# Modulated state-space layers followed by a routed mixture-of-experts feed-forward

A Trainium2 kernel in raw Bass, and a series of changes to it. Each change is traced through the code, then its result is given.

Thirty-two steps, four layers for each of eight batch rows, run as a software pipeline in which `body` handles step `k`, step `j = k - 1` and step `k - 2` together. In each step `cum` holds running sums of log decays, which are split into three parts and copied by DMA into `PC` and `P4`; the tensor engine forms their differences in PSUM and the scalar engine exponentiates them into `E`. Rows 24 to 31 of each 32-row slice of `PC` and `nselb` add -1e30 where a target token lies in an earlier 16-token block than its source. After the steps, tokens are routed to experts by scatter, multiplied tile by tile and returned. Each engine has its own instruction stream, and explicit counting semaphores order all of them.

## The inputs

The reference program's inputs, by name, type and shape:

~~~text
L0_attn_x: float32 [8, 512, 128]
L0_attn_W_in: float32 [4, 128, 776]
L0_attn_conv_w: float32 [4, 512, 4]
L0_attn_conv_b: float32 [4, 512]
L0_attn_dt_bias: float32 [4, 8]
L0_attn_A_log: float32 [4, 8]
L0_attn_D: float32 [4, 8]
L0_attn_gate_norm_w: float32 [4, 256]
L0_attn_W_out: float32 [4, 256, 128]
L0_attn_block_norm_w: float32 [4, 128]
L0_attn_final_norm_w: float32 [128]
L0_ffn_norm_weight: float32 [128]
L0_ffn_router_w: float32 [8, 128]
L0_ffn_sw1: float32 [128, 512]
L0_ffn_sb1: float32 [512]
L0_ffn_sw2: float32 [512, 128]
L0_ffn_sb2: float32 [128]
L0_ffn_ew1: float32 [8, 128, 512]
L0_ffn_eb1: float32 [8, 512]
L0_ffn_ew2: float32 [8, 512, 128]
L0_ffn_eb2: float32 [8, 128]
L0_c: float32 [8, 128]
L0_wmod: float32 [128, 768]
~~~

## The kernel

This version passes the check below. Parts that the changes do not touch are left out, as marked.

~~~python
import concourse.bass as bass
from concourse import mybir
from contextlib import ExitStack
F32 = mybir.dt.float32
BF16 = mybir.dt.bfloat16
F32R = mybir.dt.float32r
ACT = mybir.ActivationFunctionType
ALU = mybir.AluOpType
AX = mybir.AxisListType
P = 128
NB, L, DM = 8, 512, 128
NL, DI, NH, HD, DS = 4, 256, 8, 32, 128
CH = 128
NC = L // CH
NE, HE = 8, 512
STEPS = NL * NB
EXPLN = "natural_log_exp_and_others"
C_WDT, C_BNW, C_CW, C_CB, C_DTB, C_NA, C_D, C_GW = 0, 32, 33, 49, 53, 54, 55, 57
NPAR = 60
NX = NE + 1
HT = HE // P
F_B1, F_B2, F_NW, F_FW, F_RW = 0, NX * HT, NX * HT + NX, NX * HT + NX + 1, NX * HT + NX + 2
NPAR2 = F_RW + NE
K_ID, K_MASK, K_SEL, K_SELX = 0, 128, 640, 1664
K_SELD, K_M1, K_M2, K_EPS5, K_EPS8, K_TRI = 1920, 1952, 1953, 1954, 1955, 1956
NCST = K_TRI + 64
W_COL = [DI, DI + P, 2 * DI, 2 * DI + DS, 0, P]
X0, X1, TB, TC = 0, 1, 2, 3
SILU_TURN = [3, 4, 1, 5]
I32 = mybir.dt.int32
CAP = NB * L
SLOTS = NE * CAP
TW = 512
NT = 2 * NB * L // TW + NE - 1
ROW = DM + 2
PAD = 1 << 20
WR = 2 * HE + 8
XD = 6
TURN_BANK = [4, 6, 7, 4]
def wait(eng, sem, value):
    if isinstance(value, int) and value <= 0:
        return
    eng.wait_ge(sem, value)
def build(nc, x, w_in, w_out, par, cst, c_t, wmod, par2, w1, w2, out):
    ctx = ExitStack()
    with ctx:
        scope = [ctx]
        def sb(name, cols, dt=F32, parts=P):
            return scope[0].enter_context(nc.sbuf_tensor(name, [parts, cols], dt))
        def sem(name):
            return ctx.enter_context(nc.semaphore(name))
        bank = [ctx.enter_context(nc.psum_tensor(f"bank{i}", [P, 512], F32)) for i in range(8)]
        h = sb("h", NB * L)
        xT = sb("xT", NB * L)
        PAR = sb("PAR", NL * NPAR)
        CST = sb("CST", NCST)
        MOD = sb("MOD", 48)
        ident = CST[:, K_ID:K_ID + P]
        eps5, eps8 = CST[:, K_EPS5:K_EPS5 + 1], CST[:, K_EPS8:K_EPS8 + 1]
        mean128 = sb("mean128", P)
        mean256 = sb("mean256", P)
# ... lines 62 to 67 left out
        RW = sb("RW", HE)
        WS = sb("WS", 2 * HE, F32R)
        SW = [sb(f"SW{w}", 2 * HE, F32R) for w in range(2)]
        PADT = sb("PADT", 8 * ROW)
        WD = nc.dram_tensor("WD", [2 * NE * P, WR], F32, kind="Internal").ap()
        XS = nc.dram_tensor("XS", [SLOTS, ROW], F32, kind="Internal").ap()
        RS = nc.dram_tensor("RS", [2 * NB * L, DM], F32, kind="Internal").ap()
# ... lines 75 to 90 left out
        WA = [sb(f"WA{t}", P) for t in range(6)]
        WDT = sb("WDT", 32)
# ... lines 93 to 106 left out
        E = [sb(f"E{g}", 512) for g in range(2)]
        M = [sb(f"M{i}", 512) for i in range(4)]
        S = [None] + [sb(f"S{c}", DI) for c in range(1, NC)]
# ... lines 110 to 113 left out
        WO = sb("WO", 2 * DM)
# ... lines 115 to 129 left out
        IDX = [sb(f"IDX{i}", 8, I32) for i in range(2)]
# ... lines 131 to 134 left out
        TM = sb("TM", 2 * NT, I32)
        W1B = [sb(f"W1B{i}", WR, F32R) for i in range(2)]
        W2B = [sb(f"W2B{i}", WR, F32R) for i in range(2)]
        XR = [sb(f"XR{i}", 4 * ROW) for i in range(XD)]
        y = [sb(f"y{i}", L) for i in range(2)]
        DG, gbB = sb("DG", NB * DM), sb("gbB", NB * DM)
        RA = [sb(f"RA{b}", L) for b in range(NB)]
        RB = [sb(f"RB{b}", L) for b in range(NB)]
        def first_bank(n):
            return bank[0 if n == 0 else 5]
        def second_bank(n):
            return bank[0 if n == 0 else 6]
        def down_bank(q):
            return bank[4 if q < NB else 4 + q % 2]
        def own_set(n):
            return 0 if n == 0 else 1
        s_x = [sem(f"x{q}_in") for q in range(4)]
        s_cst, s_par, s_mod = sem("cst_in"), sem("par_in"), sem("mod_in")
        const_v, const_p = sem("const_v"), sem("const_p")
        bn_v, rstd_a, xn_v, xt_mm, xt_ev = sem("bn_v"), sem("rstd_a"), sem("xn_v"), sem("xt_mm"), sem("xt_ev")
        xr_mm = sem("xr_mm")
        cs_a, mod_mm, mod_v = sem("cs_a"), sem("mod_mm"), sem("mod_v")
        wa = [sem(f"wa{t}") for t in range(6)]
        zc_a, dec_a = sem("zc_a"), sem("dec_a")
        tap_v = [sem(f"tap{t}_v") for t in range(4)]
        s_wo, p4_in = sem("wo_in"), sem("p4_in")
        wdt_a, hup, sqh_a, ms_mm, rb_a, hn_v = sem("wdt_a"), sem("hup"), sem("sqh_a"), sem("ms_mm"), sem("rb_a"), sem("hn_v")
        dt_mm, pj_mm, silu_a, dtc_v, dta_a, tr_mm = sem("dt_mm"), sem("pj_mm"), sem("silu_a"), sem("dtc_v"), sem("dta_a"), sem("tr_mm")
        up_a, da_a, part_p, step_p = sem("up_a"), sem("da_a"), sem("part_p"), sem("step_p")
        g_v, below_p = sem("g_v"), sem("below_p")
        g_mm, t_mm, t_ev, d_mm, e_a, m_v, y_mm = sem("g_mm"), sem("t_mm"), sem("t_ev"), sem("d_mm"), sem("e_a"), sem("m_v"), sem("y_mm")
        px_p, st_mm, s_v, e2_mm, e2_a, yi_mm = sem("px_p"), sem("st_mm"), sem("s_v"), sem("e2_mm"), sem("e2_a"), sem("yi_mm")
        fin_v, fin_p, wos_a = sem("fin_v"), sem("fin_p"), sem("wos_a")
        sq_a, ss_mm, ry_a, out_mm, o_v = sem("sq_a"), sem("ss_mm"), sem("ry_a"), sem("out_mm"), sem("o_v")
        s_ffw, s_out = sem("ffw_in"), sem("out_done")
        setup_v = sem("setup_v")
        raw_in, split_p, unit_out, pad_out = [sem(n) for n in ("raw_in", "split_p", "unit_out", "pad_out")]
        padt_p, iota_p = sem("padt_p"), sem("iota_p")
        s1_a, s1_v, fms_mm, mean_mm = sem("s1_a"), sem("s1_v"), sem("fms_mm"), sem("mean_mm")
        s2_a, var_mm, nrm_v, mod2_v, msm_mm = sem("s2_a"), sem("var_mm"), sem("nrm_v"), sem("mod2_v"), sem("msm_mm")
        n_v, nh_a, nl_v, lg_mm, ex_a = [sem(n) for n in ("n_v", "nh_a", "nl_v", "lg_mm", "ex_a")]
        tx_mm, stage_a, dest_p, rt_v, pos_mm = [sem(n) for n in ("tx_mm", "stage_a", "dest_p", "rt_v", "pos_mm")]
# ... lines 177 to 207 left out
        def scattered(eng, n):
            for c in range(8):
                wait(eng, xs_out[c], 16 * n)
        def returned(eng, i):
            for c in range(4):
                wait(eng, rs_out[4 * (i % 2) + c], 16 * (i // 2 + 1))
        block = ctx.enter_context(nc.Block())
        @block.sync
        def _(sp):
            def rows(src, at, n):
                return src[bass.ds(at, P * n)].rearrange("(p n) -> p n", n=n)
            def load_input(q):
                sp.dma_start(xin[:, q * 1024:(q + 1) * 1024].rearrange("p (n d) -> p n d", d=DM),
                             x[q * 1024:(q + 1) * 1024, :].rearrange("(n p) d -> p n d", p=P)).then_inc(s_x[q], 16)
            load_input(0)
            sp.dma_start(CST[:, :], cst).then_inc(s_cst, 16)
            sp.dma_start(cT[:, :], c_t).then_inc(s_mod, 16)
            sp.dma_start(wm[:, :], wmod).then_inc(s_mod, 16)
# ... lines 226 to 237 left out
            def body(k, A, B, C, N, W=None):
# ... lines 239 to 246 left out
                    wait(sp, wos_a, 2 * j)
                    sp.dma_start(WO_raw[:, :], rows(w_out, at_j, 2 * DM)).then_inc(s_wo, 16)
                if N:
                    at = [sp.snap((k + 1) // NB * (6 * P * P) + t * P * P) for t in range(6)]
                for t in range(6):
                    if N:
                        wait(sp, pj_mm, 6 * k + t + 1)
                        sp.dma_start(WA[t][:, :], rows(w_in, at[t], P)).then_inc(wa[t], 16)
                if A:
                    if B:
                        wait(sp, d_mm, 8 * k)
                    wait(sp, part_p, 4 * k + 4)
                    if not B:
                        wait(sp, const_v, 10)
                    for c in range(NC):
                        q = 32 * c
                        sp.dma_start(PC[q:q + 24, :], p2[q:q + 24, :]).then_inc(p4_in, 16)
                    for c in range(1, NC):
                        sp.dma_start(P4[:, c * CH:(c + 1) * CH], p2[32 * c:32 * c + 32, :]).then_inc(p4_in, 16)
                if W == "up" or W == "down":
                    first = sp.snap((k - 3) * P)
                    wait(sp, split_p, 2 * k)
                    sp.dma_start(WD[bass.ds(first, P), 0:2 * HE], WS[:, :].bitcast(F32)).then_inc(unit_out, 16)
                    sp.wait_ge(padt_p, 2)
                    for half in range(2):
                        slot = sp.snap((k - 3) * 2048 + half * 1024)
                        sp.dma_start(XS[bass.ds(slot, 1024), :].rearrange("(p n) d -> p (n d)", p=P),
                                     PADT[:, :]).then_inc(pad_out, 16)
            steps_with_weights(sp, body)
            def load_slots(i):
                row = sp.value_load(TM[0:1, i:i + 1], min_val=0, max_val=SLOTS - TW)
                if i >= XD:
                    returned(sp, i - XD)
                sp.dma_start(XR[i % XD][:, :], XS[bass.ds(row, TW), :].rearrange("(p n) d -> p (n d)", p=P)).then_inc(xr_in[i % XD], 16)
            def load_up(i):
                unit = sp.value_load(TM[0:1, NT + i:NT + i + 1], min_val=0, max_val=(NE - 1) * P)
                if i >= 2:
                    wait(sp, r_a, HT * (NB + i - 1))
                sp.dma_start(W1B[i % 2][:, 0:2 * HE + HT].bitcast(F32), WD[bass.ds(unit, P), 0:2 * HE + HT]).then_inc(w1_in[i % 2], 16)
            def load_down(i):
                unit = sp.value_load(TM[0:1, NT + i:NT + i + 1], min_val=0, max_val=(NE - 1) * P)
                if i >= 2:
                    wait(sp, es_a, NB + i - 1)
                sp.dma_start(W2B[i % 2][:, 0:2 * HE + 1].bitcast(F32), WD[bass.ds(unit + NE * P, P), 0:2 * HE + 1]).then_inc(w2_in[i % 2], 16)
# ... lines 291 to 318 left out
        def _(pe):
# ... lines 320 to 334 left out
            def turn_input(b, odd):
                wait(pe, xn_v, b + 1)
                wait(pe, hup, b - 1)
                for n in range(4):
                    ins = nc.tensor.transpose(bank[2 + 4 * odd][:, n * P:(n + 1) * P], xn[odd][:, n * P:(n + 1) * P], ident)
                ins.then_inc(xt_mm, 1)
            for b in range(4):
                turn_input(b, b % 2)
            pe.wait_ge(const_v, 2)
            pe.wait_ge(sqh_a, 1)
            mm(bank[0][:, :], mean128[:, :], sqh[:, :], start=True, stop=True).then_inc(ms_mm, 1)
# ... lines 346 to 355 left out
            def mean(n):
                wait(pe, s1_v, 3 * n + 2)
                wait(pe, s1_a, 3 * n + 2)
                mm(first_bank(n)[:, :], mean128[:, :], xT[:, n * L:(n + 1) * L], start=True, stop=True).then_inc(mean_mm, 1)
            def variance(n):
                wait(pe, s2_a, 6 * n + 1)
                wait(pe, ex_a, n)
                if n == 0:
                    wait(pe, s1_v, 3)
                mm(second_bank(n)[:, :], mean128[:, :], sqf[own_set(n)][:, :], start=True, stop=True).then_inc(var_mm, 1)
            def square_mean_of_m(n):
                wait(pe, s2_a, 6 * n + 4)
                mm(second_bank(n)[:, :], mean128[:, :], sqf[own_set(n)][:, :], start=True, stop=True).then_inc(msm_mm, 1)
            def logits(n):
                wait(pe, n_v, n + 1)
                for c in range(4):
                    ins = mm(second_bank(n)[:, 8 * c:8 * c + 8], nT[n % 2][:, c * P:(c + 1) * P], PAR2[:, F_RW:F_RW + NE],
                             start=True, stop=True)
                ins.then_inc(lg_mm, 1)
            def body(k, A, B, C, N):
# ... lines 376 to 388 left out
                def project(t):
                    wait(pe, wa[t], 16 * (k + 1))
                    wait(pe, tap_v[t - 2], 4 * (k + 1))
                    mm(bank[t % 2][:, :], WA[t][:, :], hn[:, :], start=True, stop=True).then_inc(pj_mm, 1)
# ... lines 393 to 417 left out
                        wait(pe, t_ev, 4 * j + 1)
                    for n, t in enumerate((X0, X1, TB)):
                        ins = nc.tensor.transpose(bank[TURN_BANK[c]][:, n * P:(n + 1) * P],
                                                  xbc[t][:, c * CH:(c + 1) * CH], ident)
                    ins.then_inc(t_mm, 1)
                def decays(n):
                    pair, g = 2 * (n // 2), n % 2
                    for b in range(2):
                        if n:
                            wait(pe, e_a, 8 * j + 2 * n + b - 1)
                        else:
                            if b == 0:
                                wait(pe, p4_in, 112 * (j + 1))
                            wait(pe, fin_v, 4 * j - 1 + b)
                        q = 32 * (pair + b)
                        mm(bank[2 + b][:, :], PC[q:q + 32, :], nselb[q:q + 32, g * 512:(g + 1) * 512],
                           start=True, stop=False, tile_position=(q, 0))
                    for n4 in range(4):
                        hh = 4 * g + n4
                        for b in range(2):
                            q = 32 * (pair + b)
                            ins = mm(bank[2 + b][:, n4 * P:(n4 + 1) * P], selb[q:q + 32, hh * P:(hh + 1) * P],
                                     PC[q:q + 32, :], start=False, stop=(n4 == 3), tile_position=(q, 0))
                            if n4 == 3:
                                ins.then_inc(d_mm, 1)
                def within(c):
# ... lines 444 to 448 left out
                    elif c == 0:
                        wait(pe, t_ev, 4 * j + 3)
                    for hh in range(NH):
                        q = 32 * (hh % 4)
                        ins = mm(bank[6 + hh // 4][q:q + 32, c * CH:(c + 1) * CH], dtx[c][:, hh * HD:(hh + 1) * HD],
# ... lines 454 to 456 left out
                if B:
                    decays(0)
                    wait(pe, silu_a, 6 * j + 6)
                    wait(pe, s_v, 5 * j)
                    for c in range(NC):
                        cs = slice(c * CH, (c + 1) * CH)
                        ins = mm(bank[5][:, cs], xbc[TB][:, cs], xbc[TC][:, cs], start=True, stop=True)
# ... lines 464 to 538 left out
                if B:
                    wait(pe, s_v, 5 * j + 5)
                    for t in range(2):
                        wait(pe, e_a, 8 * j + 7 + t)
                        for c in range(1, NC):
                            cs = slice(c * CH, (c + 1) * CH)
                            ins = mm(bank[2 + t][:, cs], S[c][:, t * P:(t + 1) * P], xbc[TC][:, cs], start=True, stop=True)
                        ins.then_inc(yi_mm, 1)
                if B and not A:
                    logits(0)
            def project_early(n, t):
                wait(pe, wa[t], 16 * (n + 1))
                wait(pe, hn_v, n + 1)
                mm(bank[t][:, :], WA[t][:, :], hn[:, :], start=True, stop=True).then_inc(pj_mm, 1)
            pe.wait_ge(rb_a, 1)
            pe.wait_ge(xt_ev, NB)
            project_early(0, 0)
            project_early(0, 1)
            pe.wait_ge(const_v, 10)
            pe.wait_ge(hup, NB)
            def up(q, t, w, xh, xl):
                wait(pe, r_a, HT * (q - 1) + t + 1)
                hi, lo = w[:, t * P:(t + 1) * P], w[:, HE + t * P:HE + (t + 1) * P]
                mm(bank[t][:, :], hi, xh, start=True, stop=False)
                mm(bank[t][:, :], lo, xh, start=False, stop=False)
                mm(bank[t][:, :], hi, xl, start=False, stop=True).then_inc(u_mm, 1)
            def down(q, t, w):
                if t == 0:
                    wait(pe, es_a, q if q <= NB else q - 1)
                dst = down_bank(q)
                hi, lo = w[:, t * P:(t + 1) * P], w[:, HE + t * P:HE + (t + 1) * P]
# ... lines 570 to 638 left out
            def turn_result(i):
                wait(pe, es_a, NB + i + 1)
                wait(pe, y_v, i)
                for c in range(4):
                    ins = nc.tensor.transpose(bank[6][:, c * P:(c + 1) * P], es[:, c * P:(c + 1) * P], ident)
                ins.then_inc(yt_mm, 1)
# ... lines 645 to 678 left out
        def _(act):
# ... lines 680 to 687 left out
            def take_input(first, last):
                with act.Fori(first, last) as i:
                    for odd in range(2):
                        b = 2 * i + odd
                        act.wait_ge(xr_mm, b + 1)
                        f(xT[:, bass.ds(act.snap(b * L), L)], bank[2 * odd + 1][:, :], ACT.Copy).then_inc(xt_ev, 1)
# ... lines 694 to 699 left out
            def modulate_input(b, odd):
                act.wait_ge(xt_mm, b + 1)
                f(h[:, bass.ds(act.snap(b * L), L)], bank[2 + 4 * odd][:, :], ACT.Identity, scale=MOD[:, bass.ds(b + 8, 1)],
                  bias=MOD[:, bass.ds(b, 1)]).then_inc(hup, 1)
            def norm_square(n):
                wait(act, dt_mm, n)
                f(WDT[:, :], PAR[:, bass.ds(n // NB * NPAR + C_WDT, 32)], ACT.Copy).then_inc(wdt_a, 1)
                wait(act, hup, n + 1)
                wait(act, ms_mm, n)
                f(sqh[:, :], h[:, bass.ds(n % NB * L, L)], ACT.Square).then_inc(sqh_a, 1)
            def norm_log(n):
                wait(act, ms_mm, n + 1)
                f(lnm[:, :], bank[0][:, :], ACT.Ln, bias=eps5).then_inc(rb_a, 1)
            def norm_root(n):
                wait(act, rb_a, 2 * n + 1)
                wait(act, hn_v, n)
                f(rB[:, :], lnm[:, :], ACT.Exp, scale=-0.5).then_inc(rb_a, 1)
# ... lines 717 to 759 left out
            def square_m(n):
                wait(act, mod2_v, n + 1)
                wait(act, var_mm, n + 1)
                f(sqf[own_set(n)][:, :], nT[n % 2][:, :], ACT.Square).then_inc(s2_a, 1)
# ... lines 764 to 770 left out
            def halve(n):
                wait(act, n_v, n + 1)
                wait(act, u_mm, HT * (n - 1))
                f(nH[:, (n % 2) * L:(n % 2 + 1) * L], nT[n % 2][:, :], ACT.Copy).then_inc(nh_a, 1)
            def exp_logits(n):
                wait(act, lg_mm, n + 1)
                wait(act, rt_v, 20 * (n - 1) + 1)
                f(pr[:, :], second_bank(n)[:, 0:32], ACT.Exp, scale=-1.0).then_inc(ex_a, 1)
            def body(k, A, B, C, N):
                j, i2 = k - 1, k - 2
                def decay_exp(i):
                    wait(act, d_mm, 8 * j + i + 1)
                    wait(act, m_v, 8 * j + i - 1)
                    f(E[i % 2][:, :], bank[2 + i % 2][:, :], ACT.Exp).then_inc(e_a, 1)
                def row_exp(t):
                    wait(act, e2_mm, 2 * j + 1 + t)
                    if t == 0:
                        wait(act, fin_v, 4 * j)
                    f(E2[t][:, :], bank[4][:, 128:512], ACT.Exp).then_inc(e2_a, 1)
                def tap(t):
                    wait(act, pj_mm, 6 * k + t + 1)
                    wait(act, silu_a, 6 * (k - 1) + SILU_TURN[t] + 1)
                    f(cv[t][:, :], bank[t % 2][:, :], ACT.Identity, scale=PAR[:, bass.ds(pk + C_CW + 4 * t + 3, 1)],
                      bias=PAR[:, bass.ds(pk + C_CB + t, 1)]).then_inc(tap_v[t], 1)
# ... lines 795 to 809 left out
                if A:
                    wait(act, dta_a, 5 * k + 1)
                    f(ex[:, :], ax[:, :], ACT.Exp, scale=-1.0).then_inc(dta_a, 1)
                if B:
                    decay_exp(1)
                if A:
                    wait(act, dta_a, 5 * k + 2)
                    f(ln1[:, :], ex[:, :], ACT.Ln, bias=1.0).then_inc(dta_a, 1)
                if B:
                    for c in range(3):
# ... lines 820 to 916 left out
            def relu(q, t, bias):
                wait(act, u_mm, HT * q + t + 1)
                wait(act, hl_v, HT * (q - 1) + t + 1)
                f(hr[t][:, :], bank[t][:, :], ACT.Relu, bias=bias).then_inc(r_a, 1)
# ... lines 921 to 927 left out
            def put_tokens(n):
                wait(act, tx_mm, n + 1)
                scattered(act, n - 1)
                rows = stage[n % 2][:, :].rearrange("p (s k d) -> p s k d", s=4, k=2)
                for part in range(2):
                    f(rows[:, :, part, 0:DM], bank[7][:, :].rearrange("p (s d) -> p s d", s=4), ACT.Copy).then_inc(stage_a, 1)
            def keep_base(n):
                wait(act, bt_mm, n + 1)
                f(h[:, n * L:(n + 1) * L], bank[7][:, :], ACT.Copy).then_inc(base_a, 1)
# ... lines 937 to 962 left out
            def high_slots(i):
                wait(act, xt2_mm, i + 1)
                wait(act, u_mm, HT * (NB + i - 1))
                f(nH[:, (i % 2) * L:(i % 2 + 1) * L], bank[7][:, :], ACT.Copy).then_inc(xh_a, 1)
# ... lines 967 to 989 left out
        def _(dve):
            tt, ts, stt = nc.vector.tensor_tensor, nc.vector.tensor_scalar, nc.vector.scalar_tensor_tensor
            cp = nc.vector.tensor_copy
            nc.vector.memset(mean128[:, :], 1.0 / DM).then_inc(const_v, 1)
            nc.vector.memset(mean256[:, :], 1.0 / DI).then_inc(const_v, 1)
            nc.vector.memset(ones_row[:, :], 1.0).then_inc(const_v, 1)
            nc.vector.memset(onesb[:, :], 1.0).then_inc(const_v, 1)
            for n in range(32):
                if n % 8 == 0:
# ... lines 999 to 1004 left out
            dve.wait_ge(rstd_a, 1)
            cp(MOD[:, :], bank[4][:, 0:48]).then_inc(mod_v, 1)
            ts(PAR[:, :].rearrange("p (l n) -> p l n", n=NPAR)[:, :, C_NA],
               PAR[:, :].rearrange("p (l n) -> p l n", n=NPAR)[:, :, C_NA], -1.0, None, ALU.mult).then_inc(const_p, 1)
            dve.wait_ge(mod_v, 1)
            m3 = MOD[:, :].rearrange("p (a i b) -> p a i b", a=2, i=3)
            g2 = gsg[:, :].rearrange("p (a b) -> p a b", a=2)
            ts(m3[:, :, 1, :], m3[:, :, 1, :], 1.0, None, ALU.add).then_inc(mod_v, 1)
            ts(g2, m3[:, :, 2, :], 0.0, 2.0, ALU.is_ge, ALU.mult).then_inc(mod_v, 1)
            dve.wait_ge(mod_v, 3)
            ts(g2, g2, -1.0, None, ALU.add).then_inc(mod_v, 1)
            dve.wait_ge(mod_v, 4)
            tt(m3[:, :, 2, :], m3[:, :, 2, :], g2, ALU.mult).then_inc(mod_v, 1)
            dve.wait_ge(mod_v, 5)
            stt(out=m3[:, :, 2, :], in0=m3[:, :, 2, :], scalar=0.25, in1=g2, op0=ALU.max, op1=ALU.mult).then_inc(mod_v, 1)
            dve.wait_ge(rstd_a, 3)
            mvv = mv[:, :].rearrange("p (n two) -> p n two", two=2)
# ... lines 1022 to 1033 left out
            def four(t):
                return t[:, :].rearrange("p (s e) -> p s e", s=4)
            def pairs(t):
                return t[:, :].rearrange("p (s e f) -> p s e f", s=4, e=NE)
# ... lines 1038 to 1047 left out
            def centre(n):
                wait(dve, mean_mm, n + 1)
                wait(dve, s1_v, 3 * n + 2)
                tt(nT[n % 2][:, :], xT[:, n * L:(n + 1) * L], first_bank(n)[:, :], ALU.subtract).then_inc(s1_v, 1)
            def modulate(n):
# ... lines 1053 to 1056 left out
                wait(dve, nrm_v, n + 1)
                ts(m, m, MOD[:, n + 32:n + 33], MOD[:, n + 24:n + 25], ALU.mult, ALU.add).then_inc(mod2_v, 1)
            def scale(n):
                wait(dve, s2_a, 6 * n + 6)
                wait(dve, s2_a, 6 * n + 4)
                m = nT[n % 2][:, :]
                stt(out=m, in0=m, scalar=PAR2[:, F_NW:F_NW + 1], in1=rf[own_set(n)][:, :], op0=ALU.mult, op1=ALU.mult).then_inc(n_v, 1)
            def halve(n):
                half = slice((n % 2) * L, (n % 2 + 1) * L)
                wait(dve, nh_a, n + 1)
                tt(nL[:, half], nT[n % 2][:, :], nH[:, half].bitcast(F32), ALU.subtract).then_inc(nl_v, 1)
            def r(ins, n, own=None):
                ins.then_inc(rt_v, 1)
                if own:
                    wait(dve, rt_v, 20 * n + own)
            def twice(t):
                return t[:, :].rearrange("p (k q) -> p k q", k=2)
# ... lines 1074 to 1108 left out
            def gate():
                dve.wait_ge(s_ffw, 16)
                tt(gaf[:, :], MOD[:, 16:24], PAR2[:, F_FW:F_FW + 1].to_broadcast([P, NB]), ALU.mult).then_inc(setup_v, 1)
                dve.wait_ge(setup_v, 1)
            def body(k, A, B, C, N):
# ... lines 1114 to 1128 left out
                def causal_products():
                    g = bank[5][:, :].rearrange("p (c t) -> p c t", c=NC)
                    wait(dve, g_mm, j + 1)
                    tt(g, g, causal[:, :].unsqueeze(1).to_broadcast([P, NC, CH]), ALU.mult).then_inc(g_v, 1)
                def apply_decay(i):
                    c = 2 * (i // 4) + i % 2
                    wait(dve, e_a, 8 * j + i + 1)
                    if i == 0:
                        wait(dve, g_v, j + 1)
                    wait(dve, y_mm, 4 * j + c - 1)
                    stt(out=M[i % 4][:, :].rearrange("p (n t) -> p n t", n=4),
# ... lines 1140 to 1142 left out
                def running_sum():
                    wait(dve, da_a, k + 1)
                    nc.vector.tensor_tensor_scan(cum[:, :], ones_row[:, :], dA[:, :], 0.0, ALU.mult, ALU.add).then_inc(dtc_v, 1)
                def chunk_decay():
                    wait(dve, part_p, 4 * k + 4)
                    ts(spend[:, :], CST[:, K_SELD:K_SELD + 32], p2[:, CH - 1:CH], None, ALU.mult).then_inc(dtc_v, 1)
                def scale_out():
                    wait(dve, out_mm, i2 + 1)
                    wait(dve, ry_a, 2 * i2 + 2)
                    wait(dve, hup, NB + i2)
                    tt(o_sb[:, :], bank[7][:, :], rY[:, :], ALU.mult).then_inc(o_v, 1)
# ... lines 1154 to 1205 left out
                if B:
                    wait(dve, st_mm, 2 * j + 1)
                    wait(dve, yi_mm, 2 * j)
                    cp(S[1][:, :], bank[4][:, 0:DI]).then_inc(s_v, 1)
                    wait(dve, dec_a, j + 1)
                    for c in range(2, NC):
                        wait(dve, s_v, 5 * j + 2 * c - 3)
                        tt(stmp[:, :].rearrange("p (h d) -> p h d", h=NH), S[c - 1][:, :].rearrange("p (h d) -> p h d", h=NH),
                           dec[:, (c - 1) * NH:c * NH].unsqueeze(2).to_broadcast([P, NH, HD]), ALU.mult).then_inc(s_v, 1)
                        wait(dve, s_v, 5 * j + 2 * c - 2)
                        if c == 3:
                            wait(dve, st_mm, 2 * j + 2)
                        new = bank[4][:, DI:2 * DI] if c == 2 else bank[5][:, 0:DI]
                        tt(S[c][:, :], stmp[:, :], new, ALU.add).then_inc(s_v, 1)
                    if not A:
                        scale(0)
                        halve(0)
                    for t in range(2):
                        if t == 0:
                            wait(dve, y_mm, 4 * j + 4)
                        wait(dve, fin_p, 4 * j - 2 + 2 * t)
                        stt(out=yt[t][:, :], in0=xbc[t][:, :], scalar=PAR[:, bass.ds(pj + C_D + t, 1)],
                            in1=bank[6 + t][:, :], op0=ALU.mult, op1=ALU.add).then_inc(fin_v, 1)
                    for t in range(2):
                        wait(dve, yi_mm, 2 * j + 1 + t)
                        wait(dve, e2_a, 2 * j + 1 + t)
                        tt(ti[t][:, :], bank[2 + t][:, 128:512], E2[t][:, :], ALU.mult).then_inc(fin_v, 1)
            def norm_apply(n):
                wait(dve, rb_a, 2 * n + 2)
                wait(dve, pj_mm, 6 * n)
                stt(out=hn[:, :], in0=h[:, bass.ds(n % NB * L, L)], scalar=PAR[:, bass.ds(n // NB * NPAR + C_BNW, 1)],
                    in1=rB[:, :], op0=ALU.mult, op1=ALU.mult).then_inc(hn_v, 1)
            norm_apply(0)
            dve.wait_ge(s_cst, 16)
            ts(causal[:, :], CST[:, K_MASK:K_MASK + P], 0.0, None, ALU.is_ge).then_inc(const_v, 1)
            cp(selb[:, :], CST[:, K_SEL:K_SEL + 1024]).then_inc(const_v, 1)
            dve.wait_ge(below_p, NC)
            ts(ex[:, :], u[:, :], 0.0, -1e30, ALU.is_lt, ALU.mult).then_inc(const_v, 1)
            dve.wait_ge(const_v, 7)
            stt(out=nselb[:, :].rearrange("p (h t) -> p h t", h=NH), in0=CST[:, K_SEL:K_SEL + 1024].rearrange("p (h t) -> p h t", h=NH),
                scalar=-1.0, in1=ex[:, :].unsqueeze(1).to_broadcast([P, NH, P]), op0=ALU.mult, op1=ALU.add).then_inc(const_v, 1)
            ts(PC[:, :], u[:, :], 0.0, None, ALU.is_equal).then_inc(const_v, 1)
            cp(selxb[:, :], CST[:, K_SELX:K_SELX + 256]).then_inc(const_v, 1)
            def halves(q, t):
                wait(dve, r_a, HT * q + t + 1)
                wait(dve, dn_mm, HT * (q - 1) + t + 1)
                cp(hH[t][:, :], hr[t][:, :]).then_inc(hh_v, 1)
                wait(dve, hh_v, HT * q + t + 1)
                tt(hL[t][:, :], hr[t][:, :], hH[t][:, :].bitcast(F32), ALU.subtract).then_inc(hl_v, 1)
            def add_shared(n):
                xb = xT[:, n * L:(n + 1) * L]
                wait(dve, es_a, n + 1)
                stt(out=xb, in0=es[:, :], scalar=MOD[:, 40 + n:41 + n], in1=xb, op0=ALU.mult, op1=ALU.add).then_inc(fo_v, 1)
            def front(n):
                rank(n)
# ... lines 1261 to 1276 left out
            def t_(ins, own):
                ins.then_inc(map_v, 1)
                wait(dve, map_v, own)
            def map_tiles():
                ends = end[:, 0:7].unsqueeze(1).to_broadcast([P, NT, 7])
                g3, t3 = ge[:, :].rearrange("p (i e) -> p i e", e=7), gt[:, :].rearrange("p (i e) -> p i e", e=7)
                t_(tt(cnt[:, :], run[:, :], first_slot[:, :], ALU.subtract), 1)
                t_(tt(cmp8[:, :].rearrange("p (e j) -> p e j", e=NE), cnt[:, :].unsqueeze(2).to_broadcast([P, NE, 8]),
                      tile_at[:, :].unsqueeze(1).to_broadcast([P, NE, 8]), ALU.is_gt), 2)
                t_(nc.vector.tensor_reduce(til[:, :], cmp8[:, :].rearrange("p (e j) -> p e j", e=NE), AX.X, ALU.add), 3)
# ... lines 1287 to 1297 left out
            def gates():
                for b in range(NB):
                    ts(DG[:, b * DM:(b + 1) * DM], ident, MOD[:, 40 + b:41 + b], None, ALU.mult).then_inc(dg_v, 1)
            def low_slots(i):
                half = slice((i % 2) * L, (i % 2 + 1) * L)
                wait(dve, xh_a, i + 1)
                tt(nL[:, half], bank[7][:, :], nH[:, half].bitcast(F32), ALU.subtract).then_inc(xl_v, 1)
# ... lines 1305 to 1321 left out
            dve.wait_ge(hup, NB + STEPS)
            stt(out=utb[:, :], in0=CST[:, K_MASK:K_MASK + P], scalar=0.0, in1=ident, op0=ALU.is_ge, op1=ALU.subtract).then_inc(setup_v, 1)
            nc.vector.memset(m40[:, :], 0.0).then_inc(setup_v, 1)
            dve.wait_ge(iota_p, 3)
            cp(run[:, :], first_slot[:, :]).then_inc(setup_v, 1)
            for n in range(NB):
                front(n)
# ... lines 1329 to 1333 left out
            weigh(NT - 1)
            for b in range(NB):
                ab = RA[b][:, :].rearrange("p (s d) -> p s d", s=4)
                dve.wait_ge(ra_in[b], 32)
                tt(RA[b][:, :], RA[b][:, :], RB[b][:, :], ALU.add).then_inc(fin_sum, 1)
                wait(dve, fin_sum, b + 1)
                tt(ab, ab, gbB[:, b * DM:(b + 1) * DM].unsqueeze(1).to_broadcast([P, 4, DM]), ALU.mult).then_inc(fin_gb, 1)
                wait(dve, fin_gb, b + 1)
                tt(RA[b][:, :], RA[b][:, :], h[:, b * L:(b + 1) * L], ALU.add).then_inc(fin_o, 1)
        @block.gpsimd
        def _(pool):
            tt = nc.gpsimd.tensor_tensor
            for c in range(NC):
                nc.gpsimd.iota(u[32 * c:32 * c + 32, :], pattern=[[1, 8], [0, 16]], base=24, channel_multiplier=-1,
                               allow_small_or_imprecise_dtypes=True).then_inc(below_p, 1)
                pool.wait_ge(below_p, c + 1)
            nc.gpsimd.memset(PADT[:, :], 0.0).then_inc(padt_p, 1)
            pool.wait_ge(padt_p, 1)
            nc.gpsimd.iota(PADT[:, :].bitcast(I32).rearrange("p (n d) -> p n d", d=ROW)[:, :, ROW - 1], pattern=[[0, 8]], base=PAD,
                           channel_multiplier=0).then_inc(padt_p, 1)
            def body(k, A, B, C, N, W=None):
                j, i2 = k - 1, k - 2
                if A:
                    wait(pool, dta_a, 5 * k + 3)
                    wait(pool, tr_mm, k)
                    tt(dt_[:, :], u[:, :], ln1[:, :], ALU.add).then_inc(step_p, 1)
                if B:
                    wait(pool, dta_a, 5 * j + 5)
                    for c in range(NC):
                        xv = xtok[c][:, 0:DI].rearrange("p (h d) -> p h d", h=NH)
                        wait(pool, t_ev, 4 * j + c + 1)
                        wait(pool, y_mm, 4 * j - 3 + c)
                        tt(dtx[c][:, :].rearrange("p (h d) -> p h d", h=NH), xv,
                           DTW[:, 32 * c:32 * c + NH].unsqueeze(2).to_broadcast([P, NH, HD]), ALU.mult).then_inc(px_p, 1)
                        if c < NC - 1:
                            if c == 0:
                                wait(pool, st_mm, 2 * j)
                            tt(xw[c][:, :].rearrange("p (h d) -> p h d", h=NH), xv,
                               DTW[:, P + 32 * c:P + 32 * c + NH].unsqueeze(2).to_broadcast([P, NH, HD]),
                               ALU.mult).then_inc(px_p, 1)
                if A:
                    wait(pool, dtc_v, 2 * k + 1)
                    tt(p0[:, :], cum[:, :], CST[:, K_M1:K_M1 + 1].to_broadcast([P, CH]), ALU.mult).then_inc(part_p, 1)
                    wait(pool, part_p, 4 * k + 1)
                    tt(r1[:, :], cum[:, :], p0[:, :], ALU.add).then_inc(part_p, 1)
                    wait(pool, part_p, 4 * k + 2)
                    tt(p1[:, :], r1[:, :], CST[:, K_M2:K_M2 + 1].to_broadcast([P, CH]), ALU.mult).then_inc(part_p, 1)
                    wait(pool, part_p, 4 * k + 3)
                    wait(pool, p4_in, 112 * k)
                    tt(p2[:, :], r1[:, :], p1[:, :], ALU.add).then_inc(part_p, 1)
                    wait(pool, dta_a, 5 * k + 4)
                    tt(wdec[:, :], dt_[:, :], ecs[:, :], ALU.mult).then_inc(step_p, 1)
                if W:
                    dst = SW[k - 1] if W == "shared" else WS
                    wait(pool, raw_in, 16 * k)
                    if W != "shared":
                        wait(pool, unit_out, 16 * (k - 1))
                    tt(dst[:, 0:HE], RW[:, :], ones_row[:, 0:1].to_broadcast([P, HE]), ALU.mult).then_inc(split_p, 1)
                    wait(pool, split_p, 2 * k - 1)
                    tt(dst[:, HE:2 * HE], RW[:, :], dst[:, 0:HE].bitcast(F32), ALU.subtract).then_inc(split_p, 1)
                if C:
# ... lines 1395 to 1405 left out
            steps_with_weights(pool, body)
            exact = dict(allow_small_or_imprecise_dtypes=True)
            nc.gpsimd.iota(first_slot[:, :], pattern=[[CAP, NE]], base=0, channel_multiplier=0, **exact).then_inc(iota_p, 1)
            nc.gpsimd.iota(tile_at[:, :], pattern=[[TW, NE]], base=0, channel_multiplier=0, **exact).then_inc(iota_p, 1)
            nc.gpsimd.iota(tile_no[:, :], pattern=[[1, NT]], base=0, channel_multiplier=0, **exact).then_inc(iota_p, 1)
            pool.wait_ge(pad_out, 16 * 4 * NE)
            for n in range(NB):
                rows = stage[n % 2][:, :].bitcast(I32).rearrange("p (s k d) -> p s k d", s=4, k=2)
                scattered(pool, n - 1)
                nc.gpsimd.iota(rows[:, :, :, ROW - 1], pattern=[[P, 4], [CAP, 2]], base=n * L, channel_multiplier=1).then_inc(dest_p, 1)
                pool.wait_ge(dest_p, n + 1)
                pool.wait_ge(stage_a, 2 * n + 2)
                pool.wait_ge(rt_v, 20 * n + 19)
                for c in range(8):
                    s_, k_ = c // 2, c % 2
                    wait(pool, xs_out[c], 16 * n)
                    nc.gpsimd.indirect_dma_start(XS[:, :], bass.IndirectOffsetOnAxis(ap=IDX[n % 2][:, 4 * k_ + s_:4 * k_ + s_ + 1], axis=0),
                                                 stage[n % 2][:, c * ROW:(c + 1) * ROW], None).then_inc(xs_out[c], 16)
            for i in range(NT):
                pool.wait_ge(y_v, i + 1)
                for c in range(4):
                    wait(pool, rs_out[4 * (i % 2) + c], 16 * (i // 2))
                    nc.gpsimd.indirect_dma_start(
                        RS[:, :],
                        bass.IndirectOffsetOnAxis(ap=XR[i % XD][:, (c + 1) * ROW - 1:(c + 1) * ROW].bitcast(I32), axis=0),
                        y[i % 2][:, c * DM:(c + 1) * DM], None, bounds_check=2 * CAP - 1, oob_is_err=False).then_inc(rs_out[4 * (i % 2) + c], 16)
def constants():
    import numpy as np
    c = np.zeros((P, NCST), np.float32)
    p, t = np.arange(P)[:, None], np.arange(P)[None, :]
    c[:, K_ID:K_ID + P] = p == t
    c[:, K_MASK:K_MASK + 512] = np.tile(np.where(t >= p, 0.0, -1e30), (1, 4))
    row, head = p % 32, p % 8
    used = row < 24
    c[:, K_SEL:K_SEL + 1024] = used & (head == np.arange(1024)[None, :] // P)
    c[:, K_SELX:K_SELX + 256] = used & (head == np.arange(256)[None, :] // HD)
    q = np.arange(32)[None, :]
    c[:, K_SELD:K_SELD + 32] = used & (head == q % 8) & (p // 32 == q // 8)
    c[:, K_M1] = -(row[:, 0] >= 8).astype(np.float32)
    c[:, K_M2] = -(row[:, 0] >= 16).astype(np.float32)
    c[:, K_EPS5], c[:, K_EPS8] = 1e-5, 1e-8
    e = np.arange(64)[None, :]
    c[:, K_TRI:K_TRI + 64] = (e % 8) < (e // 8)
    return c
def parameters(v):
    import numpy as np
    out = np.zeros((P, NL, NPAR), np.float32)
    w_dt = v["L0_attn_W_in"][:, :, 768:776]
    for part in range(3):
        out[:, :, C_WDT + 8 * part:C_WDT + 8 * part + 8] = w_dt.transpose(1, 0, 2)
        for c in range(NC):
            q = 32 * c + 8 * part
            out[q:q + 8, :, C_DTB] = v["L0_attn_dt_bias"].T
# ... lines 1459 to 1462 left out
    out[:, :, C_CB:C_CB + 4] = v["L0_attn_conv_b"].reshape(NL, 4, P).transpose(2, 0, 1)
    out[:, :, C_D:C_D + 2] = np.repeat(v["L0_attn_D"], HD, axis=1).reshape(NL, 2, P).transpose(2, 0, 1)
    out[:, :, C_GW:C_GW + 2] = v["L0_attn_gate_norm_w"].reshape(NL, 2, P).transpose(2, 0, 1)
    return out.reshape(P, NL * NPAR)
def feed_forward(v):
    import numpy as np
    out = np.zeros((P, NPAR2), np.float32)
    b1 = np.concatenate([v["L0_ffn_sb1"][None], v["L0_ffn_eb1"]])
    out[:, F_B1:F_B1 + NX * HT] = b1.reshape(NX * HT, P).T
    out[:, F_B2:F_B2 + NX] = np.concatenate([v["L0_ffn_sb2"][None], v["L0_ffn_eb2"]]).T
    out[:, F_NW] = v["L0_ffn_norm_weight"]
    out[:, F_FW] = v["L0_attn_final_norm_w"]
    out[:, F_RW:F_RW + NE] = v["L0_ffn_router_w"].T
    w1 = np.concatenate([v["L0_ffn_sw1"][None], v["L0_ffn_ew1"]]).transpose(1, 0, 2).reshape(P, NX * HE)
    w2 = np.concatenate([v["L0_ffn_sw2"][None], v["L0_ffn_ew2"]]).reshape(NX, HT, P, DM)
    w2 = w2.transpose(2, 0, 1, 3).reshape(P, NX * HE)
    return out, np.ascontiguousarray(w1), np.ascontiguousarray(w2)
def projection(v):
    import numpy as np
    return np.stack([v["L0_attn_W_in"][:, :, c:c + P] for c in W_COL], axis=1).reshape(-1)
def kernel(**inputs):
# ... lines 1484 to 1502 left out
    args = [nc.dram_tensor(n, a.shape, mybir.dt.from_np(a.dtype), kind="ExternalInput").ap() for n, a in arrays.items()]
    out = nc.dram_tensor("out", (NB * L, DM), F32, kind="ExternalOutput").ap()
# ... lines 1505 to 1508 left out
~~~

## The check

Each version is built for the chip and then run in the instruction-level simulator with its race detector on. The run must end, and the outputs must be finite and agree with the reference within bounds. A version can fail by a data race (a PSUM bank conflict among them), a semaphore race, a deadlock, NaN or inf, wrong values, a read of memory that it has not written, or a refusal by the build. The simulator fills memory that was never written with NaN and refuses most reads of bytes that still belong to an earlier tile.

## Change 1, to the kernel above

~~~diff
--- before.py
+++ after.py
@@ -161,7 +161,7 @@
         wdt_a, hup, sqh_a, ms_mm, rb_a, hn_v = sem("wdt_a"), sem("hup"), sem("sqh_a"), sem("ms_mm"), sem("rb_a"), sem("hn_v")
         dt_mm, pj_mm, silu_a, dtc_v, dta_a, tr_mm = sem("dt_mm"), sem("pj_mm"), sem("silu_a"), sem("dtc_v"), sem("dta_a"), sem("tr_mm")
         up_a, da_a, part_p, step_p = sem("up_a"), sem("da_a"), sem("part_p"), sem("step_p")
-        g_v, below_p = sem("g_v"), sem("below_p")
+        g_v = sem("g_v")
         g_mm, t_mm, t_ev, d_mm, e_a, m_v, y_mm = sem("g_mm"), sem("t_mm"), sem("t_ev"), sem("d_mm"), sem("e_a"), sem("m_v"), sem("y_mm")
         px_p, st_mm, s_v, e2_mm, e2_a, yi_mm = sem("px_p"), sem("st_mm"), sem("s_v"), sem("e2_mm"), sem("e2_a"), sem("yi_mm")
         fin_v, fin_p, wos_a = sem("fin_v"), sem("fin_p"), sem("wos_a")
@@ -256,11 +256,7 @@
                     if B:
                         wait(sp, d_mm, 8 * k)
                     wait(sp, part_p, 4 * k + 4)
-                    if not B:
-                        wait(sp, const_v, 10)
-                    for c in range(NC):
-                        q = 32 * c
-                        sp.dma_start(PC[q:q + 24, :], p2[q:q + 24, :]).then_inc(p4_in, 16)
+                    sp.dma_start(PC[:, :], p2[:, :]).then_inc(p4_in, 16)
                     for c in range(1, NC):
                         sp.dma_start(P4[:, c * CH:(c + 1) * CH], p2[32 * c:32 * c + 32, :]).then_inc(p4_in, 16)
                 if W == "up" or W == "down":
@@ -427,7 +423,7 @@
                             wait(pe, e_a, 8 * j + 2 * n + b - 1)
                         else:
                             if b == 0:
-                                wait(pe, p4_in, 112 * (j + 1))
+                                wait(pe, p4_in, 64 * (j + 1))
                             wait(pe, fin_v, 4 * j - 1 + b)
                         q = 32 * (pair + b)
                         mm(bank[2 + b][:, :], PC[q:q + 32, :], nselb[q:q + 32, g * 512:(g + 1) * 512],
@@ -554,7 +550,7 @@
             pe.wait_ge(xt_ev, NB)
             project_early(0, 0)
             project_early(0, 1)
-            pe.wait_ge(const_v, 10)
+            pe.wait_ge(const_v, 8)
             pe.wait_ge(hup, NB)
             def up(q, t, w, xh, xl):
                 wait(pe, r_a, HT * (q - 1) + t + 1)
@@ -1239,12 +1235,7 @@
             dve.wait_ge(s_cst, 16)
             ts(causal[:, :], CST[:, K_MASK:K_MASK + P], 0.0, None, ALU.is_ge).then_inc(const_v, 1)
             cp(selb[:, :], CST[:, K_SEL:K_SEL + 1024]).then_inc(const_v, 1)
-            dve.wait_ge(below_p, NC)
-            ts(ex[:, :], u[:, :], 0.0, -1e30, ALU.is_lt, ALU.mult).then_inc(const_v, 1)
-            dve.wait_ge(const_v, 7)
-            stt(out=nselb[:, :].rearrange("p (h t) -> p h t", h=NH), in0=CST[:, K_SEL:K_SEL + 1024].rearrange("p (h t) -> p h t", h=NH),
-                scalar=-1.0, in1=ex[:, :].unsqueeze(1).to_broadcast([P, NH, P]), op0=ALU.mult, op1=ALU.add).then_inc(const_v, 1)
-            ts(PC[:, :], u[:, :], 0.0, None, ALU.is_equal).then_inc(const_v, 1)
+            ts(nselb[:, :], CST[:, K_SEL:K_SEL + 1024], -1.0, None, ALU.mult).then_inc(const_v, 1)
             cp(selxb[:, :], CST[:, K_SELX:K_SELX + 256]).then_inc(const_v, 1)
             def halves(q, t):
                 wait(dve, r_a, HT * q + t + 1)
@@ -1343,10 +1334,6 @@
         @block.gpsimd
         def _(pool):
             tt = nc.gpsimd.tensor_tensor
-            for c in range(NC):
-                nc.gpsimd.iota(u[32 * c:32 * c + 32, :], pattern=[[1, 8], [0, 16]], base=24, channel_multiplier=-1,
-                               allow_small_or_imprecise_dtypes=True).then_inc(below_p, 1)
-                pool.wait_ge(below_p, c + 1)
             nc.gpsimd.memset(PADT[:, :], 0.0).then_inc(padt_p, 1)
             pool.wait_ge(padt_p, 1)
             nc.gpsimd.iota(PADT[:, :].bitcast(I32).rearrange("p (n d) -> p n d", d=ROW)[:, :, ROW - 1], pattern=[[0, 8]], base=PAD,
@@ -1379,7 +1366,7 @@
                     wait(pool, part_p, 4 * k + 2)
                     tt(p1[:, :], r1[:, :], CST[:, K_M2:K_M2 + 1].to_broadcast([P, CH]), ALU.mult).then_inc(part_p, 1)
                     wait(pool, part_p, 4 * k + 3)
-                    wait(pool, p4_in, 112 * k)
+                    wait(pool, p4_in, 64 * k)
                     tt(p2[:, :], r1[:, :], p1[:, :], ALU.add).then_inc(part_p, 1)
                     wait(pool, dta_a, 5 * k + 4)
                     tt(wdec[:, :], dt_[:, :], ecs[:, :], ALU.mult).then_inc(step_p, 1)
~~~

The change drops the `iota` on `u`, the `below_p` semaphore and the block terms in rows 24 to 31 of `PC` and `nselb`, copies `p2` to `PC` in one DMA, and lowers the `p4_in` and `const_v` counts. Two things are to be checked: whether every `p4_in` and `const_v` threshold matches the increments now issued, and whether `E` stays finite at the entries that `causal` zeroes.

Per step the sync engine now issues one DMA into `PC` and three into `P4`, 4 × 16 = 64 on `p4_in`, and the two waits ask for `64 * (j + 1)` and `64 * k`. `const_v` gets four increments from the memsets and one each for `causal`, `selb`, `nselb` and `selxb`, which is the eight that the tensor engine awaits. The counts match.

`decays` leaves cum[t] - cum[s] in `bank[2 + b]`: `nselb` subtracts the sum at s and `selb` adds the sum at t. The running sums of log decays fall along a chunk, so for s > t the difference is positive and spans up to 127 steps. The removed rows put -1e30 wherever t lies in an earlier 16-token block, so at most 15 steps could add up. Now `used = row < 24` makes rows 24 to 31 of `nselb` zero.

`f(E[i % 2][:, :], bank[2 + i % 2][:, :], ACT.Exp)` takes the bare difference. Above about 88, a mean step of 0.7 over the chunk, the fp32 exponential is infinite. The zeros of `causal` sit in `bank[5]` and do not keep an infinity out of `E`.

Verdict: it produces NaN or inf.

Result: the version produced NaN or inf.

~~~text
NonfiniteError: dt.float32@bank2_set:[[512, 128], [1, 512]]_acted has 1815 nonfinite elements, 2.76947021484375%
~~~

## Change 2, to the kernel above

~~~diff
--- before.py
+++ after.py
@@ -21,7 +21,7 @@
 HT = HE // P
 F_B1, F_B2, F_NW, F_FW, F_RW = 0, NX * HT, NX * HT + NX, NX * HT + NX + 1, NX * HT + NX + 2
 NPAR2 = F_RW + NE
-K_ID, K_MASK, K_SEL, K_SELX = 0, 128, 640, 1664
+K_ID, K_MASK, K_BLK, K_IND, K_SEL, K_SELX = 0, 128, 256, 384, 640, 1664
 K_SELD, K_M1, K_M2, K_EPS5, K_EPS8, K_TRI = 1920, 1952, 1953, 1954, 1955, 1956
 NCST = K_TRI + 64
 W_COL = [DI, DI + P, 2 * DI, 2 * DI + DS, 0, P]
@@ -257,7 +257,7 @@
                         wait(sp, d_mm, 8 * k)
                     wait(sp, part_p, 4 * k + 4)
                     if not B:
-                        wait(sp, const_v, 10)
+                        wait(sp, const_v, 9)
                     for c in range(NC):
                         q = 32 * c
                         sp.dma_start(PC[q:q + 24, :], p2[q:q + 24, :]).then_inc(p4_in, 16)
@@ -554,7 +554,7 @@
             pe.wait_ge(xt_ev, NB)
             project_early(0, 0)
             project_early(0, 1)
-            pe.wait_ge(const_v, 10)
+            pe.wait_ge(const_v, 9)
             pe.wait_ge(hup, NB)
             def up(q, t, w, xh, xl):
                 wait(pe, r_a, HT * (q - 1) + t + 1)
@@ -1239,12 +1239,9 @@
             dve.wait_ge(s_cst, 16)
             ts(causal[:, :], CST[:, K_MASK:K_MASK + P], 0.0, None, ALU.is_ge).then_inc(const_v, 1)
             cp(selb[:, :], CST[:, K_SEL:K_SEL + 1024]).then_inc(const_v, 1)
-            dve.wait_ge(below_p, NC)
-            ts(ex[:, :], u[:, :], 0.0, -1e30, ALU.is_lt, ALU.mult).then_inc(const_v, 1)
-            dve.wait_ge(const_v, 7)
             stt(out=nselb[:, :].rearrange("p (h t) -> p h t", h=NH), in0=CST[:, K_SEL:K_SEL + 1024].rearrange("p (h t) -> p h t", h=NH),
-                scalar=-1.0, in1=ex[:, :].unsqueeze(1).to_broadcast([P, NH, P]), op0=ALU.mult, op1=ALU.add).then_inc(const_v, 1)
-            ts(PC[:, :], u[:, :], 0.0, None, ALU.is_equal).then_inc(const_v, 1)
+                scalar=-1.0, in1=CST[:, K_BLK:K_BLK + P].unsqueeze(1).to_broadcast([P, NH, P]), op0=ALU.mult, op1=ALU.add).then_inc(const_v, 1)
+            cp(PC[:, :], CST[:, K_IND:K_IND + P]).then_inc(const_v, 1)
             cp(selxb[:, :], CST[:, K_SELX:K_SELX + 256]).then_inc(const_v, 1)
             def halves(q, t):
                 wait(dve, r_a, HT * q + t + 1)
@@ -1343,10 +1340,6 @@
         @block.gpsimd
         def _(pool):
             tt = nc.gpsimd.tensor_tensor
-            for c in range(NC):
-                nc.gpsimd.iota(u[32 * c:32 * c + 32, :], pattern=[[1, 8], [0, 16]], base=24, channel_multiplier=-1,
-                               allow_small_or_imprecise_dtypes=True).then_inc(below_p, 1)
-                pool.wait_ge(below_p, c + 1)
             nc.gpsimd.memset(PADT[:, :], 0.0).then_inc(padt_p, 1)
             pool.wait_ge(padt_p, 1)
             nc.gpsimd.iota(PADT[:, :].bitcast(I32).rearrange("p (n d) -> p n d", d=ROW)[:, :, ROW - 1], pattern=[[0, 8]], base=PAD,
@@ -1434,8 +1427,10 @@
     c = np.zeros((P, NCST), np.float32)
     p, t = np.arange(P)[:, None], np.arange(P)[None, :]
     c[:, K_ID:K_ID + P] = p == t
-    c[:, K_MASK:K_MASK + 512] = np.tile(np.where(t >= p, 0.0, -1e30), (1, 4))
+    c[:, K_MASK:K_MASK + P] = np.where(t >= p, 0.0, -1e30)
     row, head = p % 32, p % 8
+    c[:, K_BLK:K_BLK + P] = np.where((row >= 24) & (t // 16 < row - 24), -1e30, 0.0)
+    c[:, K_IND:K_IND + P] = (row >= 24) & (t // 16 == row - 24)
     used = row < 24
     c[:, K_SEL:K_SEL + 1024] = used & (head == np.arange(1024)[None, :] // P)
     c[:, K_SELX:K_SELX + 256] = used & (head == np.arange(256)[None, :] // HD)
~~~

The change takes the block mask and the block indicator from new `CST` columns `K_BLK` and `K_IND` instead of computing them from `u` on the chip, and lowers two `const_v` waits to 9. Two things are to be checked: whether the new columns equal the former values in every row and no reader needs the old mask copies there, and whether `const_v` reaches 9 exactly when `selxb` is written.

In row r of each 32-row slice `u` held 24 - r + t // 16, from `base=24`, `channel_multiplier=-1` and `pattern=[[1, 8], [0, 16]]`. So `u` below 0 meant t // 16 < r - 24, and `u` equal to 0 meant t // 16 == r - 24; below row 24 it was at least 1, giving zero for both. `K_BLK` and `K_IND` store these same two tests with `row = p % 32`, in columns 256 to 383 and 384 to 511, clear of `K_SEL` at 640. The two printed mask readers, for `causal` and `utb`, take `K_MASK:K_MASK + P`, columns 128 to 255. `dve.wait_ge(s_cst, 16)` precedes the new reads.

`const_v` rises with the four memsets to 4, then `causal` 5, `selb` 6, `nselb` 7, `PC` 8, `selxb` 9. The dropped wait for 7 guarded `ex`, which `nselb` no longer reads. Nine is the total, so it is reached when `selxb` and all before it are complete. The first DMA into `PC` and the tensor engine's loop both start after `cp(PC[:, :], CST[:, K_IND:K_IND + P])`.

Verdict: it passes the check.

Result: the version passed the check.

## Change 3, on top of change 2

This one passes the check and is taken as given; a later change starts from it.

~~~diff
--- before.py
+++ after.py
@@ -161,7 +161,7 @@
         wdt_a, hup, sqh_a, ms_mm, rb_a, hn_v = sem("wdt_a"), sem("hup"), sem("sqh_a"), sem("ms_mm"), sem("rb_a"), sem("hn_v")
         dt_mm, pj_mm, silu_a, dtc_v, dta_a, tr_mm = sem("dt_mm"), sem("pj_mm"), sem("silu_a"), sem("dtc_v"), sem("dta_a"), sem("tr_mm")
         up_a, da_a, part_p, step_p = sem("up_a"), sem("da_a"), sem("part_p"), sem("step_p")
-        g_v, below_p = sem("g_v"), sem("below_p")
+        g_v = sem("g_v")
         g_mm, t_mm, t_ev, d_mm, e_a, m_v, y_mm = sem("g_mm"), sem("t_mm"), sem("t_ev"), sem("d_mm"), sem("e_a"), sem("m_v"), sem("y_mm")
         px_p, st_mm, s_v, e2_mm, e2_a, yi_mm = sem("px_p"), sem("st_mm"), sem("s_v"), sem("e2_mm"), sem("e2_a"), sem("yi_mm")
         fin_v, fin_p, wos_a = sem("fin_v"), sem("fin_p"), sem("wos_a")
~~~

## Change 4, on top of change 2

~~~diff
--- before.py
+++ after.py
@@ -1427,10 +1427,8 @@
     c = np.zeros((P, NCST), np.float32)
     p, t = np.arange(P)[:, None], np.arange(P)[None, :]
     c[:, K_ID:K_ID + P] = p == t
-    c[:, K_MASK:K_MASK + P] = np.where(t >= p, 0.0, -1e30)
+    c[:, K_MASK:K_MASK + 512] = np.tile(np.where(t >= p, 0.0, -1e30), (1, 4))
     row, head = p % 32, p % 8
-    c[:, K_BLK:K_BLK + P] = np.where((row >= 24) & (t // 16 < row - 24), -1e30, 0.0)
-    c[:, K_IND:K_IND + P] = (row >= 24) & (t // 16 == row - 24)
     used = row < 24
     c[:, K_SEL:K_SEL + 1024] = used & (head == np.arange(1024)[None, :] // P)
     c[:, K_SELX:K_SELX + 256] = used & (head == np.arange(256)[None, :] // HD)
~~~

The change makes `constants` fill 512 columns from `K_MASK` with four copies of the causal mask and drops the lines that fill the `K_BLK` and `K_IND` columns. Two things are to be checked: whether the `K_BLK` columns give `nselb` the block mask in rows 24 to 31 and zero elsewhere, and whether the `K_IND` columns give `PC` the zero-one block indicator in those rows.

Columns 256 to 383, which `nselb` adds as `K_BLK`, now hold the second copy of the causal mask: -1e30 wherever t < p, with p the absolute partition, in all 128 rows. `nselb` needs zero in rows 0 to 23 of each 32-row slice and a 16-token block test in rows 24 to 31. It gets the plain mask in every row.

Columns 384 to 511, copied to `PC` as `K_IND`, hold the third copy. The DMAs write only `PC[q:q + 24, :]`, so rows 24 to 31 keep -1e30 where s < p in place of zeros and ones.

`decays(0)` with q = 0 multiplies `PC[q:q + 32, :]` by `nselb`. In row 31 both factors are -1e30 for every s < 31 and t < 31, and their product is 1e60, beyond the fp32 limit of about 3.4e38. A 31 by 31 corner of each head's square in `bank[2]` becomes infinite. Rows 0 to 23 hold a second fault, finite products near 1e30 whose exponential is infinite, but that appears only at `decay_exp`, after this matmul.

Verdict: it produces NaN or inf.

Result: the version produced NaN or inf.

~~~text
NonfiniteError: unnamed has 961 nonfinite elements, 5.865478515625%
~~~

## Change 5, on top of change 3

~~~diff
--- before.py
+++ after.py
@@ -427,7 +427,7 @@
                             wait(pe, e_a, 8 * j + 2 * n + b - 1)
                         else:
                             if b == 0:
-                                wait(pe, p4_in, 112 * (j + 1))
+                                wait(pe, p4_in, 64 * (j + 1))
                             wait(pe, fin_v, 4 * j - 1 + b)
                         q = 32 * (pair + b)
                         mm(bank[2 + b][:, :], PC[q:q + 32, :], nselb[q:q + 32, g * 512:(g + 1) * 512],
~~~

The change lowers the `p4_in` threshold that the tensor engine awaits in `decays` from `112 * (j + 1)` to `64 * (j + 1)`. Two things are to be checked: whether all DMAs of the step into `PC` have landed at every `j` when `decays` reads it, and whether the later reads of `P4` in the step are ordered after the DMAs that fill it.

Each step the sync engine issues four DMAs into `PC` and three into `P4`, all with `.then_inc(p4_in, 16)`: 7 × 16 = 112. The awaited 64 equals four transfers, but the count does not say which. The Trainium skill's page "DMA: Bandwidth & Descriptors" gives a rule by which a transfer over 24 partitions runs on 12 engines, and states that the sequencer posts the remaining counts, here 4, at once, and that an intermediate value does not tell which bytes have landed. The four `PC` copies thus post 16 counts with no data, and `P4` copies add theirs while `PC` rows are in flight. At j = 0 `decays` can read an unfinished `PC`.

At j = 2 the threshold is 192. `wait(pool, p4_in, 112 * k)` holds the write of `p2`, and so the copies of step 2, until 224. The wait is met before those copies are even issued.

The three `P4` DMAs stand last in each step, and 64 of 112 leaves counts outside. No other printed tensor engine wait on `p4_in` orders its reads of `P4` after them. The semaphore is raced.

Verdict: it fails with a semaphore race.

Result: the version failed with a semaphore race.

~~~text
SemaphoreRace: PE (I-1817) waits for semaphore $131 p4_in >= 64, which can be met by SP (I-84) (incremented it to 16), SP (I-85) (incremented it to 32), SP (I-86) (incremented it to 48), SP (I-87) (incremented it to 64) and also by SP (I-87) (incremented it to 64), SP (I-88) (incremented it to 80), SP (I-89) (incremented it to 96), SP (I-90) (incremented it to 112): on hardware the wait may pass after either.
~~~
